# A change to a kernel

A Trainium2 kernel in raw Bass. Each change is traced through the code before it is run; then its result is given, and at the end why.

## The inputs

The reference program's inputs, by name, type and shape:

~~~text
x: float32 [625, 512]
src: int32 [10000]
dst: int32 [10000]
edge_attr_64: float32 [10000, 64]
edge_weight: float32 [10000]
node_vec1: float32 [625, 1]
L0_gnn_W_e: float32 [8, 512, 64]
L0_gnn_W_r: float32 [8, 512, 64]
L0_gnn_a: float32 [8, 320]
L0_ffn_w_gate: float32 [1408, 512]
L0_ffn_w_up: float32 [1408, 512]
L0_ffn_w_down: float32 [512, 1408]
L1_gnn_Wm: float32 [512, 256]
L1_gnn_bm: float32 [256]
L1_gnn_W1: float32 [512, 128]
L1_gnn_b1: float32 [128]
L1_gnn_gamma: float32 [128]
L1_gnn_beta: float32 [128]
L1_gnn_W2: float32 [128, 512]
L1_gnn_b2: float32 [512]
L1_ffn_gate_w: float32 [512, 8]
L1_ffn_W1: float32 [8, 512, 64]
L1_ffn_W2: float32 [8, 64, 512]
L1_ffn_W3: float32 [8, 512, 64]
L2_gnn_Ws: float32 [3, 576, 512]
L2_gnn_bs: float32 [3, 512]
L2_gnn_gammas: float32 [3, 512]
L2_gnn_betas: float32 [3, 512]
L2_ffn_Wg: float32 [512, 8]
L2_ffn_W1: float32 [8, 512, 64]
L2_ffn_b1: float32 [8, 64]
L2_ffn_W2: float32 [8, 64, 512]
L2_ffn_b2: float32 [8, 512]
L3_gnn_f_w1: float32 [64, 16]
L3_gnn_f_b1: float32 [16]
L3_gnn_f_w2: float32 [16, 16]
L3_gnn_f_b2: float32 [16]
L3_gnn_s1_w: float32 [4, 16, 512]
L3_gnn_s1_b: float32 [4, 512]
L3_gnn_b1_w: float32 [4, 16, 512]
L3_gnn_b1_b: float32 [4, 512]
L3_gnn_wq: float32 [4, 512, 512]
L3_gnn_bq: float32 [4, 512]
L3_gnn_wk: float32 [4, 512, 512]
L3_gnn_bk: float32 [4, 512]
L3_gnn_wv: float32 [4, 512, 512]
L3_gnn_bv: float32 [4, 512]
L3_gnn_wo: float32 [4, 512, 512]
L3_gnn_bo: float32 [4, 512]
L3_gnn_s2_w: float32 [4, 16, 512]
L3_gnn_s2_b: float32 [4, 512]
L3_gnn_b2_w: float32 [4, 16, 512]
L3_gnn_b2_b: float32 [4, 512]
L3_gnn_m_w1: float32 [4, 512, 512]
L3_gnn_m_b1: float32 [4, 512]
L3_gnn_m_w2: float32 [4, 512, 512]
L3_gnn_m_b2: float32 [4, 512]
L3_ffn_gate_w: float32 [8, 512]
L3_ffn_biases: float32 [8]
L3_ffn_w1: float32 [8, 512, 1024]
L3_ffn_w3: float32 [8, 512, 1024]
L3_ffn_w2: float32 [8, 1024, 512]
L3_ffn_sw1: float32 [512, 1024]
L3_ffn_sw3: float32 [512, 1024]
L3_ffn_sw2: float32 [1024, 512]
~~~

## The kernel

This version passes the check below. Parts that the changes do not touch are left out, as marked.

~~~python
from contextlib import ExitStack
import numpy as np
import concourse.bass as bass
from concourse import mybir
F32, F32R, BF16, I16, I32, U32 = (mybir.dt.float32, mybir.dt.float32r, mybir.dt.bfloat16,
                                  mybir.dt.int16, mybir.dt.int32, mybir.dt.uint32)
ALU, ACT, AX = mybir.AluOpType, mybir.ActivationFunctionType, mybir.AxisListType
N, E, D = 625, 10000, 512
P, NT = 125, 5
ET = E // P
GROUPS = ET // 4
CHUNKS = GROUPS // 2
PAIR_ROWS = 128 * 3053
K4 = D // 128
HEADS0, DH0 = 8, 64
# ... lines 16 to 18 left out
NEG = -1.0e30
BANK = 512
MAIN, TAIL = BANK, N - BANK
# ... lines 22 to 28 stand in the diff
ROWS_A_SLOT = 128
SPARE = 9
SLOTS_X = EXPERTS + SPARE
SHARED_0, ROUTED_0 = 0, NT
SHARED_1 = NT + 2 * SLOTS_X
LAST_UNIT = SHARED_1 + NT
# ... lines 35 to 41 stand in the diff
R_END = 4736
class Tally:
    def __init__(self, engine):
        self.engine, self.count = engine, {}
    def add(self, sem, n=1):
        self.count[sem.name] = self.count.get(sem.name, 0) + n
        return self.now(sem)
    def now(self, sem):
        return self.count.get(sem.name, 0)
# ... lines 51 to 90 left out
def bcast(row, at, n, parts):
    return row[bass.ds(at, n)].partition_broadcast(parts)
class Slot:
    def __init__(self, ap, filled, taken):
        self.ap, self.filled, self.taken = ap, filled, taken
class Slots:
    def __init__(self, slots, tally):
        self.slots, self.tally, self.turn = slots, tally, {"T": 0, "W": 0, "N": 0}
    def next(self, kind):
        s = self.slots[kind][self.turn[kind] % 2]
        self.turn[kind] += 1
        first = self.tally.count.get(s.filled.name, 0) == 0
        before = None if first else self.tally.now(s.filled)
        return s, self.tally.add(s.filled), before
    def skip(self, **kinds):
        for kind, n in kinds.items():
            for _ in range(n):
                self.next(kind)
    def align(self):
        self.turn = {"T": 0, "W": 0, "N": 0}
def program(nc, a, out, loops):
# ... lines 112 to 116 left out
            return t
    def sem(name):
        return ctx.enter_context(nc.semaphore(name))
# ... lines 120 to 125 stand in the diff
        X = sb("X", [128, NT, D])
        Y = sb("Y", [128, NT, D])
        HRT_LOW = passing("HRT_LOW", [128, 4, N + 1], F32R)
        XT = sb("XT", [128, K4 * N + 4])[:, 0:K4 * N].rearrange("p (c n) -> p c n", c=K4)
# ... lines 130 to 146 left out
        BR = sb("BR", [128, 3, D])
# ... lines 148 to 151 left out
        IOTA = sb("IOTA", [P, N], I16)
        ONES = sb("ONES", [128, 128])
# ... lines 154 to 174 left out
        U = sb("U", [P, NT, HEADS0])
# ... lines 176 to 178 left out
        BENT_SPARE = sb("BENT_SPARE", [P, N])
        VROW = sb("VROW", [96, N], BF16)
        PRODUCT = sb("PRODUCT", [128, HEADS0])
# ... lines 182 to 190 left out
        HOT0 = passing("HOT0", [128, NT, 4 * P], F32R)
        with nc.sbuf_tensor("AR_parts", [128, HR_], F32):
            HR = passing("HR", [128, NT, HEADS0, 2, DH0], F32R)
        with nc.sbuf_tensor("AR_hot", [128, 10192], F32):
            HOT1 = passing("HOT1", [128, NT, 4 * P], F32R)
# ... lines 196 to 198 left out
        def view(at, parts, *shape, dt=F32):
            n = 1
            for s in shape:
                n *= s
            words = n if dt in (F32, I32, U32) else (n + 1) // 2
            v = AR[0:parts, at:at + words]
            if dt != F32:
                v = v.bitcast(dt)[:, 0:n]
            if len(shape) == 1:
                return v
            names = "abc"[:len(shape)]
            return v.rearrange(f"p ({' '.join(names)}) -> p {' '.join(names)}",
                               **{k: s for k, s in zip(names[1:], shape[1:])})
        HT = view(HT_, 128, K4, N)
        XL = view(XL_, P, NT, D)
        HE = XL
        PT = view(PT_, P, NT, N)
# ... lines 216 to 218 left out
        GAIN, OFFSET = ([view(KT_ + 2 * D * t + D * r, P, D) for t in range(NT)] for r in range(2))
        KT = view(KT_, 128, HEADS3, N)
# ... lines 221 to 233 stand in the diff
        REST = G_ROWS[0:96, 0, :]
        NODE_ROWS = BENT_SPARE[0:96, :]
        KEY_PARTS = [THIRD[0:ET, 1024 + 64 * r:1087 + 64 * r].bitcast(BF16)[:, 0:P] for r in range(3)]
        KEY_REST = THIRD[0:ET, 1216:1216 + P]
        KEYS = view(17696, 96, 3, P, dt=BF16)
        TERMS = [WR[:, 1, k, :].rearrange("p (c n) -> p c n", c=K4) for k in range(3)]
        YF = Y[:, :, :].rearrange("p a b -> p (a b)")
# ... lines 241 to 243 left out
        ZB = YF[0:P, 2276:2532].bitcast(BF16)
# ... lines 245 to 254 left out
        TWICE = BR[0:1, 1:3, :].rearrange("p a b -> p (a b)")
# ... lines 256 to 275 left out
        TSC = [view(at, P, N * HEADS0) for at in (HR_ + 2 * NT * D, PT_)]
        BENT = [view(PT_ + 12250, P, N), BENT_SPARE[:, :]] + [
            MASK_FLAT[:, 1250 * b:1250 * (b + 1)].bitcast(F32) for b in range(2)]
        SP0 = [view(HT_ + 625 * b, P, N) for b in range(4)]
        PTS = [view(HR_ + 2 * NT * D + 5000 + 625 * b, P, NT, P) for b in range(2)]
        SG = [view(PT_ + 625 * b, 128, N) for b in range(2)]
        ROW = [view(PT_ + 1250 + 512 * b, P, D) for b in range(2)]
        MF = view(KT_, P, NT, 256)
        HB = view(V_, P, NT, 128)
        HBT = view(V_ + 640, 128, N)
        GE = [[view(PT_ + 512 * (2 * b + i), P, D) for i in range(2)] for b in range(2)]
        EMN = view(V_ + 1265, 64, N)
        EMB = view(V_ + 1890, 64, N)
        ZC = view(V_ + 1265, 16, N)
        EMR = view(KT_ + 1280, 64, N)
        COND4 = view(KT_ + 1905, 128, N)
        CT8 = view(V_, 8, N)
# ... lines 293 to 301 left out
        PS = ctx.enter_context(nc.psum_tensor("PS", [128, 8 * BANK], F32))
        slots = {}
        for kind, at, size in (("T", 0, BANK), ("W", 2 * BANK, 2 * BANK), ("N", 6 * BANK, BANK)):
            slots[kind] = [Slot(PS[:, at + k * size:at + (k + 1) * size], sem(f"filled_{kind}{k}"),
                                sem(f"taken_{kind}{k}")) for k in range(2)]
# ... lines 307 to 309 left out
        x_in, consts_in, index_in, arow_in, small_in = map(sem, (
            "x_in", "consts_in", "index_in", "arow_in", "small_in"))
# ... lines 312 to 316 left out
        start_done = sem("pool_constants")
        var_ready, rstd_ready = sem("var_ready"), sem("rstd_ready")
# ... lines 319 to 324 stand in the diff
        weighed_ready = sem("weighed_ready")
        scattered = sem("scores_scattered")
# ... lines 327 to 329 left out
        keys_ready, totals_ready = sem("keys_ready"), sem("totals_ready")
# ... lines 331 to 376 left out
        def loads(sp):
# ... lines 378 to 395 left out
            sp.dma_start(IDST[:, :], a["dst_p"].bitcast(U32)).then_inc(arow_in, 16)
            for b in range(2):
                sp.dma_start(TWICE.rearrange("p (h b d) -> p h b d", h=HEADS0, b=2)[:, :, b, :],
# ... lines 399 to 407 stand in the diff
                    sp.dma_start(ER[g % 4][lo:hi].rearrange("p a b -> p (a b)"),
                                 a["edge_attr"][lo:hi, 256 * g:256 * (g + 1)]).then_inc(edge_in[g % 4], 16)
            sp.wait_ge(clear_row_ready, 2)
            for b in range(2):
# ... lines 412 to 417 stand in the diff
                         .rearrange("p (a q) -> p a q", a=8),
                         FLAT[0].unsqueeze(1).broadcast_to([128, 8, 3053])).then_inc(scores_cleared, 16)
# ... lines 420 to 422 left out
            sp.dma_start(BI[:, :], bcast(a["biases"], 0, 8, P)).then_inc(small_in, 16)
# ... lines 424 to 427 left out
            sp.wait_ge(uv_ready, 1)
            load([mat(1, 0, "gate", 0), mat(1, 1, "up", 0), mat(1, 2, "down", 0)])
            sp.wait_ge(hr_split, NT)
# ... lines 431 to 433 left out
            for g in range(4, GROUPS + 1):
                if g < GROUPS:
# ... lines 436 to 467 left out
            sp.dma_start(EMN, bcast(a["noise"], 0, N, 64)).then_inc(noise_in, 16)
            load([mat(1, 0, "gate", 2), mat(1, 1, "up", 2), mat(1, 2, "down", 2)])
            sp.dma_start(ROWS, bcast(a["rows"], 0, R_END, P)).then_inc(rows_in, 16)
            load([(WR[:, 0, 0, 0:K4 * 256], a["Wm"]), (WR[:, 0, 1, 0:K4 * 128], a["W1"]),
                  (WR[:, 0, 2, 0:D], a["W2"])])
            load([mat(1, j, x) for j, x in enumerate(("e_W1", "e_W3", "e_W2"))])
# ... lines 474 to 481 left out
            def attention_biases(i):
                sp.dma_start(BR[0:P, 0:2, :], bcast(a["brow"], i * 3 * D, 2 * D, P).rearrange(
                    "p (a b) -> p a b", a=2)).then_inc(br_in, 16)
            def mlp_bias(i):
                sp.dma_start(BR[0:P, 2, :], bcast(a["brow"], i * 3 * D + 2 * D, D, P)).then_inc(br2_in, 16)
# ... lines 487 to 519 left out
            def shared_weights(u):
                for j, x in enumerate(("x_a", "x_b", "x_c")):
# ... lines 522 to 524 left out
            def expert_weights(e, u):
                for j, x in enumerate(("x_a", "x_b", "x_c")):
# ... lines 527 to 554 left out
        def _(pe):
            n = Tally("pe")
            psum = Slots(slots, n)
            mm = nc.tensor.matmul
            def fill(kind):
                s, _, before = psum.next(kind)
                if before is not None:
                    pe.wait_ge(s.taken, before)
                return s
# ... lines 564 to 567 left out
            def wide(s, parts, terms, lhs, rhs):
                for c0, c1 in ((0, MAIN), (MAIN, N)):
                    for k in range(terms):
                        last = mm(s.ap[0:parts, c0:c1], lhs(k), rhs(k)[:, c0:c1],
                                  start=(k == 0), stop=(k == terms - 1))
                last.then_inc(s.filled, 1)
            def narrow(s, cols, pairs):
                for k, (lhs, rhs) in enumerate(pairs):
                    last = mm(s.ap[0:P, 0:cols], lhs, rhs, start=(k == 0), stop=(k == len(pairs) - 1))
# ... lines 577 to 579 left out
            def turn_tile(t):
# ... lines 581 to 586 left out
                return s, n.now(s.filled)
# ... lines 588 to 593 left out
            def all_taken(kinds):
                for kind in kinds:
                    for s in slots[kind]:
                        pe.wait_ge(s.taken, n.now(s.filled))
            def project_wide(w, m):
                s = fill("W")
                wide(s, 128, K4, lambda k: w[:, k, 128 * m:128 * (m + 1)], lambda k: XT[:, k, :])
                return s, n.now(s.filled)
            def logits(xs, w):
                s = fill("N")
                for t in range(NT):
                    terms = [(x, k) for x in xs for k in range(K4)]
                    for j, (x, k) in enumerate(terms):
                        last = mm(s.ap[0:P, 8 * t:8 * t + 8], x[:, k, tile(t)], w[:, k, :],
                                  start=(j == 0), stop=(j == len(terms) - 1))
                last.then_inc(s.filled, 1)
            def project_narrow(w, t, cols=D, extra=()):
                s = fill("N")
                narrow(s, cols, list(extra) + [(XT[:, k, tile(t)], w[:, k, 0:cols]) for k in range(K4)])
                return s, n.now(s.filled)
# ... lines 614 to 620 left out
            mm(s.ap[0:ET, 0:1], ONES[0:1, 0:ET], SM[0:1, 1:2], start=True, stop=True).then_inc(s.filled, 1)
            s = fill("N")
            pe.wait_ge(keys_ready, 1)
            nc.tensor.transpose(s.ap[0:P, 0:ET], KEYT, ID[0:ET, 0:ET]).then_inc(s.filled, 1)
            transpose_y()
# ... lines 626 to 631 stand in the diff
                s = fill("T")
                if q == 0:
                    pe.wait_ge(keys_ready, 2)
                for k in range(4):
                    part, row = divmod(4 * q + k, 32)
                    last = mm(s.ap[0:P, P * k:P * (k + 1)], PICK[:, row:row + 1].broadcast_to([96, P]),
                              KEYS[:, part, :], start=True, stop=True)
                last.then_inc(s.filled, 1)
                return s, n.now(s.filled)
            def totals(i, marked):
# ... lines 642 to 644 left out
                for k in range(MARKS):
                    last = mm(s.ap[0:P, 4 * k:4 * k + 4], SAME[i % 2][:, k, :], CWP[:, MARKS * i + k, :],
                              start=True, stop=True)
                last.then_inc(s.filled, 1)
            for i in range(STEPS):
                marked = [keys_of_tiles(2 * i), keys_of_tiles(2 * i + 1)]
# ... lines 651 to 669 stand in the diff
                last = nc.tensor.transpose(s.ap[0:P, 16 * t:16 * (t + 1)], NODE_ROWS[0:16, tile(t)],
                                           ID[0:16, 0:16])
# ... lines 672 to 674 left out
            def zero(banks):
                for at, size in banks:
                    mm(PS[0:128, at:at + size], ZB[:, 0:128], ZB[:, 0:size], start=True,
                       stop=False, skip_group_check=True)
            def close(banks):
                for at, size in banks:
                    last = mm(PS[0:128, at:at + size], ZB[:, 0:128], ZB[:, 0:size], start=False,
                              stop=True, skip_group_check=True)
                last.then_inc(graph_filled, 1)
            def difference(m):
# ... lines 685 to 689 left out
                for k in range(NT):
                    for b in range(2):
                        last = mm(DIFF[m % 4], HOT[g % 2][0:P, k, tile(j)], HR[0:P, k, :, b, :],
                                  start=(k == 0 and b == 0), stop=(k == NT - 1 and b == 1))
                last.then_inc(diff_filled, 1)
            def edge_sums(e):
# ... lines 696 to 699 left out
                for part, rows, at in ((S1[g % PARTS][:, j, :], 128, 2), (S2[g % PARTS][:, j, 0:65], 65, 4)):
                    mm(PS[0:rows, at * BANK:at * BANK + MAIN], part, OD[e % HOTS][:, 0:MAIN],
                       start=False, stop=False, skip_group_check=True)
                    last = mm(PS[0:rows, (at + 1) * BANK:(at + 1) * BANK + TAIL], part,
# ... lines 704 to 706 left out
            pe.wait_ge(hr_split, NT)
# ... lines 708 to 725 left out
            def quantized(u):
                for k, (j, c, width) in enumerate(groups_of(u)):
                    g = fill("T")
                    pe.wait_ge(absw_ready, n.add(absw_ready))
                    mm(g.ap[:, 0:width], ONES[:, :], AW[u][k % 2][:, 0:width], start=True, stop=True)\
# ... lines 731 to 733 left out
            def left(u):
                if u == 0:
                    pe.wait_ge(uv_ready, 5)
# ... lines 737 to 741 left out
                for h in range(4):
                    last = mm(s.ap[:, P * h:P * (h + 1)], SPREAD[:, 4 * q + h, :],
                              HRT[4 * q + h][:, tile(t)].bitcast(F32), start=True, stop=True)
                last.then_inc(s.filled, 1)
                left_at.append((s, n.now(s.filled)))
            def raw(k):
# ... lines 748 to 754 left out
                for c0, c1 in ((0, MAIN), (MAIN, N)):
                    for b in range(2):
                        mm(RAW[:, c0:(c1 + 1) // 2 * 2], LEFT[:, u % 2, b, h % 4, :],
                           HRT[h][:, c0:(c1 + 1) // 2 * 2], start=(b == 0), stop=False)
                    last = mm(RAW[:, c0:c1], PICK[:, h:h + 1].broadcast_to([96, P]), VROW[:, c0:c1],
# ... lines 760 to 775 left out
            for k in range(HEADS_ALL):
# ... lines 777 to 786 left out
                for c in range(NT):
                    last = mm(o.ap[0:P, DH0 * h:DH0 * (h + 1)], PTS[k % 2][:, c, :],
                              HE[:, c, DH0 * h:DH0 * (h + 1)], start=(c == 0), stop=(c == NT - 1))
# ... lines 790 to 800 left out
            def part(s, w, m, t0, t1):
                for k in range(K4):
                    last = mm(by_tile(s)[:, t0:t1, :], w[:, k, 128 * m:128 * (m + 1)],
                              XT[:, k, P * t0:P * t1].rearrange("p (c n) -> p c n", n=P),
# ... lines 805 to 807 left out
            def two_projections(turns, wa, ma, wb, mb):
# ... lines 809 to 822 left out
                return b_, n.now(b_.filled)
            def modulation(t):
                s = fill("W")
                for q in range(2):
                    last = mm(s.ap[0:P, D * q:D * (q + 1)], CONDR[:, tile(t)], MODR[:, q, :],
                              start=True, stop=True)
                last.then_inc(s.filled, 1)
            def down(t, w, chunks):
                o = fill("N")
                for m, chunk in enumerate(chunks):
                    if t == 0:
                        copied(chunk)
                    last = mm(o.ap[0:P, :], HT[:, m, tile(t)], w[:, m, :],
# ... lines 836 to 883 left out
            for k in range(NT):
                pe.wait_ge(moved[k][0].taken, moved[k][1])
                for s, f in sides:
                    for c0, c1 in ((0, MAIN), (MAIN, N)):
                        last = mm(s.ap[0:128, c0:c1], MF[:, k, 128 * (f % 2):128 * (f % 2 + 1)],
# ... lines 889 to 891 left out
            for f in range(2):
                s = fill("W")
                wide(s, 128, NT, lambda k: MF[:, k, 128 * f:128 * (f + 1)], lambda k: PT[:, k, :])
# ... lines 895 to 903 left out
            def second(t, turned_hidden):
# ... lines 905 to 907 left out
                mm(s.ap[0:P, :], HBT[:, tile(t)], w_2, start=False, stop=True).then_inc(s.filled, 1)
# ... lines 909 to 1038 left out
            def scores(h):
                for t in range(NT):
                    s = fill("W")
                    wide(s, P, 1, lambda k: HT[:, h, tile(t)], lambda k: KT[:, h, :])
            def turn_probs(h, t):
# ... lines 1044 to 1049 left out
                return s, n.now(s.filled)
# ... lines 1051 to 1057 left out
            def values(h, moved, between):
# ... lines 1059 to 1061 left out
                for k in range(NT):
                    v_ = V[:, k, 128 * h:128 * (h + 1)]
                    one = mm(main.ap[:, 0:MAIN], v_, PTH[h % 2][:, k, 0:MAIN], start=(k == 0), stop=(k == NT - 1))
                    two = mm(rest.ap[:, 0:TAIL], v_, PTH[h % 2][:, k, MAIN:N], start=(k == 0), stop=(k == NT - 1))
# ... lines 1066 to 1069 left out
            for i in loops:
# ... lines 1071 to 1111 left out
                hidden = [(s, n.now(s.filled)) for s in slots["W"]]
# ... lines 1113 to 1128 left out
            logits([XT], WG[:, 2])
# ... lines 1130 to 1140 left out
            def stationary(k, c):
                if is_shared(k):
                    return XT[:, c, tile((k - SHARED_0) if k < ROUTED_0 else (k - SHARED_1))]
                return XGT[(k - ROUTED_0) // 2 % 2][:, c, :]
            def gate(k):
# ... lines 1146 to 1150 left out
                for c in range(K4):
                    last = mm(bank(2 + k % 2, rows_of(k)), stationary(k, c), w[:, c, :],
                              start=(c == 0), stop=(c == K4 - 1))
                last.then_inc(gate_filled, 1)
            def up(k):
# ... lines 1156 to 1158 left out
                for c in range(K4):
                    last = mm(bank(4 + k % 2, rows_of(k)), stationary(k, c), w[:, c, :],
# ... lines 1161 to 1169 left out
            def down(k):
# ... lines 1171 to 1184 left out
                for c in range(K4):
                    last = mm(bank(6 + n % 2, rows), HTX[k % 2][:, c, 0:rows], w[:, c, :],
# ... lines 1187 to 1189 left out
            def ranks():
# ... lines 1191 to 1194 left out
                mm(PS[0:P, at:at + 8 * NT], ABOVE, picks, start=True, stop=False, skip_group_check=True)
                for t in range(NT - 1):
                    mm(PS[0:P, at + 8 * (t + 1):at + 8 * NT], ONES[0:P, 0:P],
                       picks[:, t:t + 1, :].broadcast_to([P, NT - 1 - t, 8]),
                       start=False, stop=(t == NT - 2), skip_group_check=True)
                for t in range(NT):
                    last = mm(PS[0:128, at + 64:at + 72], ONES[0:P, 0:128], picks[:, t, :],
# ... lines 1202 to 1223 left out
        def _(act):
            n = Tally("act")
            psum = Slots(slots, n)
            fn = nc.scalar.activation
            def take(kind):
                s, k, _ = psum.next(kind)
                act.wait_ge(s.filled, k)
                return s
            def tile(t):
                return slice(P * t, P * (t + 1))
            for rows, name in ((SRC_ROWS, "src_p"), (DST_ROWS, "dst_p"), (WEIGHT_ROWS, "edge_weight")):
                act.dma_start(rows, a[name].rearrange("p e -> (p e)").rearrange("(m q) -> m q", q=P))\
                   .then_inc(index_in, 16)
            act.dma_start(MODW[:, 1:3, :], bcast(a["arow"], 0, 2 * D, 128).rearrange(
                "p (a b) -> p a b", a=2)).then_inc(arow_in, 16)
            act.dma_start(MODW[:, 0, :], bcast(a["arow"], 2 * D, D, 128)).then_inc(arow_in, 16)
            act.dma_start(BR[:, 0, :], bcast(a["arow"], 4 * D, D, 128)).then_inc(arow_in, 16)
            def transpose_y():
                for t in range(NT):
                    s = take("T")
                    fn(XT[:, :, tile(t)], s.ap[:, 0:4 * P].rearrange("p (c n) -> p c n", c=K4), ACT.Copy)\
# ... lines 1245 to 1247 left out
            act.wait_ge(s.taken, k)
            fn(EXP_ROWS, WEIGHT_ROWS, ACT.Exp, bias=SM[0:ET, 3:4]).then_inc(exp_ready, 1)
# ... lines 1250 to 1274 stand in the diff
                    act.wait_ge(ids_in[g // 2 % 2], 32 * (g // 4 + 1))
                if q >= 4:
                    act.wait_ge(from_ready, q - 3)
                fn(APART[q % 4], IDB[g // 2 % 2][0:P, 0, 500 * (g % 2):500 * (g % 2 + 1)], ACT.Abs,
                   bias=NODE[:, 1, k:k + 1]).then_inc(apart_ready, 1)
            def from_hot(q):
                act.wait_ge(apart_ready, q + 1)
# ... lines 1282 to 1287 stand in the diff
                act.wait_ge(diff_filled, m + 1)
# ... lines 1289 to 1297 stand in the diff
                if g == 2:
                    act.wait_ge(uv_ready, 2)
                    for r in (1, 2):
                        fn(VROW[32 * r:32 * (r + 1), :], REST[32 * r:32 * (r + 1), :], ACT.Copy)\
                            .then_inc(row_part_ready, 1)
                if g == 4:
                    act.wait_ge(uv_ready, 3)
# ... lines 1305 to 1313 stand in the diff
                            act.wait_ge(onehot_used, 4 * (g - PARTS + 1))
                        fn(S1[g % PARTS][:, :, 0:64], ER[g % 4], ACT.Copy).then_inc(high_ready, 1)
                    if k == 2:
                        act.wait_ge(edge_read, g + 1)
                        fn(S1[g % PARTS][:, :, 64:128], ERR[b], ACT.Copy).then_inc(middle_ready, 1)
                    if k == 4:
                        act.wait_ge(last_ready, g + 1)
                        fn(S2[g % PARTS][:, :, 0:64], ERR[b], ACT.Copy).then_inc(low_ready, 1)
# ... lines 1322 to 1327 left out
            for t in range(NT):
                for rows in (HRT_LOW, HRT_HIGH):
                    s = take("T")
                    if t == 0:
                        fn(rows[:, :, N:N + 1], s.ap[:, 0:4].unsqueeze(2), ACT.Copy, scale=0.0)
                    fn(rows[:, :, tile(t)], s.ap[:, 0:4 * P].rearrange("p (h n) -> p h n", h=4), ACT.Copy)\
                        .then_inc(s.taken, 1)
            act.wait_ge(graph_filled, 1)
            fn(EA1[:, :], PS[:, 2 * BANK:2 * BANK + N], ACT.Copy)
            fn(EA2[0:65, :], PS[0:65, 4 * BANK:4 * BANK + N], ACT.Copy).then_inc(graph_taken, 1)
            done = [0]
            def quantized(u, late=False):
# ... lines 1340 to 1347 left out
                act.wait_ge(loaded[(u + 1) % 2], n.now(loaded[(u + 1) % 2]) + 48)
                magnitudes(0)
                for k, (j, c, width) in enumerate(groups):
# ... lines 1351 to 1355 left out
                    fn(SCL[u][k % 2][:, 0:width], s.ap[:, 0:width], ACT.Copy, bias=1e-5, scale=1.0 / 128)\
# ... lines 1357 to 1364 left out
            def left(u):
# ... lines 1366 to 1368 left out
                if u == 0:
                    act.wait_ge(hot_built, NT * GROUPS)
                if u >= 2:
                    act.wait_ge(raw_filled, 4 * (u - 1))
                fn(LEFT[:, u % 2, 0, :, :], s.ap[:, 0:4 * P].rearrange("p (h n) -> p h n", h=4), ACT.Copy)\
                    .then_inc(scaled_ready, 1)
            def bent(k):
# ... lines 1376 to 1379 left out
                fn(BENT[k % 4], SP0[k % 4], ACT.Relu, bias=U[:, t, h:h + 1]).then_inc(bent_ready, 1)
# ... lines 1381 to 1386 left out
            def turned_head(k):
                act.wait_ge(heads_turned, k + 1)
                fn(PTS[k % 2], TURNED[:, :, 0:P], ACT.Copy).then_inc(heads_taken, 1)
# ... lines 1390 to 1396 left out
            act.wait_ge(uv_ready, 5)
# ... lines 1398 to 1413 left out
            for s in slots["N"]:
                act.wait_ge(s.filled, n.now(s.filled))
# ... lines 1416 to 1425 left out
            def turned_row(t):
                s = take("T")
                fn(XT[:, :, tile(t)], s.ap[:, 0:4 * P].rearrange("p (c n) -> p c n", c=K4), ACT.Copy)\
# ... lines 1429 to 1444 left out
            for c in range(NT):
                s = take("W")
                fn(PT[:, c, :].rearrange("p (c n) -> p c n", c=NT),
                   s.ap[0:P, 0:640].rearrange("p (c n) -> p c n", c=NT)[:, :, 0:P], ACT.Copy)\
# ... lines 1449 to 1454 left out
            for f in (2, 3, 0, 1):
                s = take("W")
                fn(HT[:, f, :], s.ap[:, 0:N], ACT.Copy).then_inc(s.taken, 1)
# ... lines 1458 to 1485 left out
            for t in range(NT):
                s = take("T")
                fn(CT8[:, tile(t)], s.ap[0:8, 0:P], ACT.Copy).then_inc(s.taken, 1)
# ... lines 1489 to 1493 left out
            for l in range(3):
                for f in range(K4):
                    s = take("W")
                    fn(HT[:, f, :], s.ap[:, 0:N], ACT.Copy).then_inc(s.taken, 1)
# ... lines 1498 to 1509 left out
            def turned_inner(t):
                s = take("T")
                fn(HT[:, :, tile(t)], s.ap[:, 0:4 * P].rearrange("p (c n) -> p c n", c=K4), ACT.Copy)\
                    .then_inc(s.taken, 1)
            transpose_y()
            fn(CONDR[:, :], COND4, ACT.Copy).then_inc(cond_rounded, 1)
            def round_weights(j, rows_in_):
                act.wait_ge(rows_in_, n.add(rows_in_, 64))
                fn(MODR[:, :, :], MODW[:, j:j + 2, :], ACT.Copy).then_inc(mod_rounded, 1)
            def modulation(t):
                s = take("W")
                fn(GAIN[t], s.ap[0:P, 0:D], ACT.Copy, bias=1.0)
                fn(OFFSET[t], s.ap[0:P, D:2 * D], ACT.Copy).then_inc(s.taken, 1)
# ... lines 1523 to 1549 left out
            def turned_probs(h):
                for t in range(NT):
                    s = take("W")
                    fn(PTH[h % 2][:, :, tile(t)], by_tile(s)[0:P], ACT.Copy).then_inc(s.taken, 1)
            for i in loops:
# ... lines 1555 to 1563 left out
                for h in range(HEADS3):
# ... lines 1565 to 1567 left out
                    fn(SHARE[h % 2].rearrange("p (c n) -> p c n", c=NT), by_tile(s), ACT.Copy).then_inc(s.taken, 1)
# ... lines 1569 to 1589 left out
            def turned_copy(n, dst, rows):
                act.wait_ge(turned, n + 1)
                fn(dst[:, :, 0:rows], bank(n % 2, 128, K4 * rows).rearrange("p (c n) -> p c n", c=K4),
                   ACT.Copy).then_inc(turned_taken, 1)
# ... lines 1594 to 1597 left out
            for k in range(LAST_UNIT + 1):
# ... lines 1599 to 1612 left out
                if k and not is_shared(k - 1) and (k - 1 - ROUTED_0) % 2 == 1:
# ... lines 1614 to 1617 left out
                    fn(YO[s % 2], bank(6 + sum_of(k - 1) % 2, ROWS_A_SLOT), ACT.Copy).then_inc(sum_copied, 1)
        @block.gpsimd
        def _(pool):
            n = Tally("pool")
            g = nc.gpsimd
            g.memset(ONES[:, :], 1.0).then_inc(start_done, 1)
# ... lines 1624 to 1639 left out
            pool.wait_ge(arow_in, 96)
            pool.wait_ge(loaded[0], 32)
            for k, (w, r) in enumerate(((0, MODW[:, 1, :]), (1, BR[:, 0, :]), (0, MODW[:, 2, :]))):
# ... lines 1643 to 1663 left out
            for m in range(ET + LEAD):
                if m < ET:
                    add_sums(m)
                if m >= LEAD:
                    put_scores(m - LEAD)
            def signed(u):
                for k, (j, c, width) in enumerate(groups_of(u)):
# ... lines 1671 to 1733 left out
            for s in range(SPARE):
                for u in range(2):
                    for j, x in enumerate(("x_a", "x_b", "x_c")):
# ... lines 1737 to 1752 left out
        def _(dve):
            n = Tally("dve")
            psum = Slots(slots, n)
            v = nc.vector
            def take(kind):
                s, k, _ = psum.next(kind)
                dve.wait_ge(s.filled, k)
                return s
# ... lines 1761 to 1784 left out
            def add_to_stream(t, s, scalar=None, dst=X):
# ... lines 1786 to 1791 left out
                dve.wait_ge(s.taken, n.now(s.filled))
# ... lines 1793 to 1796 left out
            v.memset(CWP[:, :, 0:1], 1.0)
            v.memset(KEYS, 0.0)
# ... lines 1799 to 1804 stand in the diff
            step(v.tensor_copy(KEY_PARTS[0], KEYT))
            step(v.tensor_tensor(KEY_REST, KEYT, KEY_PARTS[0], ALU.subtract))
            s = take("N")
            v.reduce_max(SM[0:1, 2:3], s.ap[0:1, 0:ET], AX.X).then_inc(s.taken, 1)
            dve.wait_ge(s.taken, n.now(s.filled))
# ... lines 1810 to 1822 left out
            last.then_inc(keys_ready, 1)
# ... lines 1824 to 1826 left out
            dve.wait_ge(s.taken, n.now(s.filled))
# ... lines 1828 to 1835 left out
            dve.wait_ge(s.taken, n.now(s.filled))
# ... lines 1837 to 1841 left out
            dve.wait_ge(arow_in, 96)
            v.tensor_copy(FS[:, 1, :], IDST[:, :])
            def mark(i):
# ... lines 1845 to 1852 left out
                dve.wait_ge(s.taken, n.now(s.filled))
# ... lines 1854 to 1857 left out
            def total(i):
                at = slice(MARKS * i, MARKS * (i + 1))
                s = take("W")
                found = s.ap[0:P, 0:4 * MARKS].rearrange("p (m c) -> p m c", c=4)
                step(v.tensor_reduce(FS[:, 5, at], found[:, :, 1:4], AX.X, ALU.add))
                v.tensor_scalar(CW[0:P, at, 0], found[:, :, 0], 1.0, None, ALU.add).then_inc(s.taken, 1)
                dve.wait_ge(s.taken, n.now(s.filled))
                v.tensor_tensor(CW[0:P, at, 1], FS[:, 5, at], FS[:, 0, at], ALU.add).then_inc(totals_ready, 1)
            def node_terms(k):
# ... lines 1867 to 1870 left out
                    return
                part = [UVT[:, j, :].rearrange("p (c h) -> p c h", c=K4) for j in range(3)]
# ... lines 1873 to 1878 stand in the diff
                    total(i - 1)
                if 5 <= i < 8:
# ... lines 1881 to 1883 left out
                t = i - NT
                s, k, _ = psum.next("N")
# ... lines 1886 to 1893 stand in the diff
                    dve.wait_ge(ids_in[g // 2 % 2], 32 * (g // 4 + 1))
                dve.wait_ge(from_ready, q + 1)
# ... lines 1896 to 1901 stand in the diff
            def scored(m):
                dve.wait_ge(weighed_ready, m + 1)
# ... lines 1904 to 1919 left out
            def high_rest(g):
                if g < GROUPS:
# ... lines 1922 to 1924 left out
            def middle_rest(g):
                if g < GROUPS:
                    dve.wait_ge(middle_ready, g + 1)
# ... lines 1928 to 1934 stand in the diff
            dve.wait_ge(weights_used, 1)
# ... lines 1936 to 1942 stand in the diff
                dve.wait_ge(sums_in, 64 * (t + 1))
                one, two = SUMS_IN
                v.tensor_tensor(CNT[:, t, :], one[:, :, 0], two[:, :, 0], ALU.add)
                v.tensor_tensor(G[:, t, :], one[:, :, 1], two[:, :, 1], ALU.add).then_inc(sums_merged, 1)
            for g in range(GROUPS + 1):
                m = 4 * (g - 1)
# ... lines 1949 to 1955 stand in the diff
                    v.tensor_tensor(REST[64:96, :], REST[64:96, :], VROW[64:96, :], ALU.subtract)\
                     .then_inc(uv_ready, 1)
# ... lines 1958 to 1968 left out
                merge(g - (GROUPS + 1 - NT))
# ... lines 1970 to 1974 left out
            step(v.tensor_scalar(UP[:, :, :, 1], U[:, :, :], -0.8, None, ALU.mult))
            for lo in (0, DH0):
                rows = slice(lo, lo + DH0)
                v.tensor_tensor(
                    SPREAD[rows, :, :].rearrange("p h (b d) -> p h b d", b=2),
                    ID[rows, rows].unsqueeze(1).unsqueeze(1).broadcast_to([DH0, HEADS0, 2, DH0]),
                    PRODUCT[rows, :].unsqueeze(2).unsqueeze(3).broadcast_to([DH0, HEADS0, 2, DH0]),
                    ALU.mult).then_inc(uv_ready, 1)
# ... lines 1983 to 1990 left out
            def quantized(u):
                for k, (j, c, width) in enumerate(groups_of(u)):
# ... lines 1993 to 2025 left out
            def add_heads(t):
# ... lines 2027 to 2035 left out
                dve.wait_ge(s.taken, n.now(s.filled))
# ... lines 2037 to 2129 left out
            def hidden(t):
# ... lines 2131 to 2133 left out
                dve.wait_ge(s.taken, n.now(s.filled))
# ... lines 2135 to 2177 left out
            def shares(first):
                step(v.tensor_copy(TW[:, :, 3:5], I8[:, :, 0:2]))
                numbers = CS[0:P, C_I8:C_I8 + 8].unsqueeze(1).broadcast_to([P, NT, 8])
                for r, z in enumerate((M8, LG)):
# ... lines 2182 to 2186 left out
            def logits():
# ... lines 2188 to 2190 left out
                dve.wait_ge(s.taken, n.now(s.filled))
# ... lines 2192 to 2212 left out
            dve.wait_ge(b.taken, n.now(b.filled))
# ... lines 2214 to 2217 left out
            for m in range(2, K4):
# ... lines 2219 to 2222 left out
                dve.wait_ge(c.taken, n.now(c.filled))
# ... lines 2224 to 2259 left out
            dve.wait_ge(s.taken, n.now(s.filled))
# ... lines 2261 to 2288 left out
            for t in range(NT + 1):
                if t < NT:
                    if t >= 2:
                        dve.wait_ge(y_ready, n.now(y_ready))
# ... lines 2293 to 2412 left out
            def seats():
                dve.wait_ge(ranks_ready, 1)
                rank = PS[0:P, 7 * BANK:7 * BANK + 8 * NT].rearrange("p (t e) -> p t e", t=NT)
                total = PS[0:128, 7 * BANK + 64:7 * BANK + 72]
# ... lines 2417 to 2556 left out
~~~

## The check

Each version is built for the chip and then run in the instruction-level simulator with its race detector on. The run must end, and the outputs must be finite and agree with the reference within bounds. A version can fail by a data race, a semaphore race, a deadlock, NaN or inf, wrong values, a read of memory that it has not written, or a refusal by the build. The simulator fills memory that was never written with NaN and refuses most reads of bytes that still belong to an earlier tile.

## Change 1, to the kernel above

~~~diff
--- before.py
+++ after.py
@@ -22,7 +22,7 @@
 MAGIC = 12582912.0
 STEPS = 10
 MARKS = ET // STEPS
-LEAD = 24
+LEAD = 20
 SCORES_AHEAD = 8
 WIDE_ROWS = (0, 112, P)
 EXPERTS = 8
@@ -35,7 +35,7 @@
 RING = 14
 HOTS = 4
 PARTS = 3
-ROWS_FILL = STEPS // 2 + 1
+ROWS_FILL = STEPS // 2
 C_ID, C_TRI, C_I8, C_FREQ, C_SHIFT, C_FRAC, C_DUMP, C_SEL = 0, 128, 253, 261, 262, 263, 264, 265
 C_END = C_SEL + D
 R_BM, R_B1, R_G1, R_BE1, R_B2, R_G2, R_BE2, R_FB1 = 0, 256, 384, 512, 640, 1152, 2688, 4224
@@ -120,6 +120,7 @@
     pair_scores = nc.dram_tensor("pair_scores", [PAIR_ROWS, HEADS0], F32, kind="Internal").ap()
     pair_sums = [nc.dram_tensor(f"pair_sums_{b}", [PAIR_ROWS, 2], F32, kind="Internal").ap()
                  for b in range(2)]
+    short_ids = nc.dram_tensor("short_ids", [2, E], I16, kind="Internal").ap()
     x_slots = nc.dram_tensor("x_slots", [ROWS_A_SLOT * SLOTS_X, D], F32, kind="Internal").ap()
     y_slots = nc.dram_tensor("y_slots", [ROWS_A_SLOT * SLOTS_X, D], F32, kind="Internal").ap()
     with ctx:
@@ -221,13 +222,14 @@
         V = view(V_, P, NT, D)
         PRB = view(PR_, P, NT, N)
         ROWS = view(PR_, P, R_END)
-        HOT = [HOT0, HOT1]
-        IDB = [view(12696 + 2000 * b, 128, 2, 1000, dt=I32) for b in range(2)]
+        HOT = [HOT1, HOT0]
+        IDB = [view(12696 + 1000 * b, 128, 2, 1000, dt=I16) for b in range(2)]
         APART = [view(16696 + 250 * b, P, 4 * P, dt=BF16) for b in range(4)]
         SAME = [view(500 * b, P, MARKS, P, dt=BF16) for b in range(2)]
         THIRD = WR[:, 0, 2, :]
         SRC_ROWS, DST_ROWS = (THIRD[0:ET, P * i:P * (i + 1)].bitcast(I32) for i in range(2))
         WEIGHT_ROWS, KEYT, EXP_ROWS = (THIRD[0:ET, P * i:P * (i + 1)] for i in range(2, 5))
+        SHORT_IDS = THIRD[0:ET, 1344:1344 + P].bitcast(I16).rearrange("p (a b) -> p a b", a=2)
         V3 = THIRD[:, 640:1024].rearrange("p (c n) -> p c n", c=K4)
         FROM = [THIRD[0:P, 1024 + 250 * b:1274 + 250 * b].bitcast(BF16) for b in range(4)]
         Z = [WR[0:P, 0, 1, D * b:D * (b + 1)] for b in range(4)]
@@ -319,6 +321,7 @@
         y_ready = sem("y_ready")
         uv_ready, hr_split = sem("uv_ready"), sem("hr_split")
         terms_ready, row_part_ready = sem("terms_ready"), sem("row_part_ready")
+        short_ids_ready, short_ids_out = sem("short_ids_ready"), sem("short_ids_out")
         ids_in = [sem(f"edge_ids_in_{b}") for b in range(2)]
         apart_ready, from_ready, hot_built = sem("apart_ready"), sem("from_ready"), sem("hot_built")
         diff_filled, diff_taken, score_ready = sem("diff_filled"), sem("diff_taken"), sem("score_ready")
@@ -399,9 +402,8 @@
                              bcast(a["arow"], 3 * D, D, 1).rearrange("p (h d) -> p h d", d=DH0))\
                   .then_inc(arow_in, 16)
             def edge_ids(j):
-                for r, name in enumerate(("src_p", "dst_p")):
-                    ids = a[name].rearrange("p e -> (p e)")
-                    sp.dma_start(IDB[j % 2][:, r, :], bcast(ids, 1000 * j, 1000, 128))\
+                for r in range(2):
+                    sp.dma_start(IDB[j % 2][:, r, :], bcast(short_ids[r], 1000 * j, 1000, 128))\
                       .then_inc(ids_in[j % 2], 16)
             def edge_rows(g):
                 for lo, hi in zip(WIDE_ROWS, WIDE_ROWS[1:]):
@@ -412,6 +414,11 @@
                 sp.dma_start(pair_sums[b].rearrange("(p q) c -> p (q c)", p=128)
                              .rearrange("p (a q) -> p a q", a=2),
                              FLAT[1].unsqueeze(1).broadcast_to([128, 2, 3053])).then_inc(sums_cleared, 16)
+            sp.wait_ge(short_ids_ready, 1)
+            for r in range(2):
+                sp.dma_start(short_ids[r].rearrange("(m q) -> m q", q=P), SHORT_IDS[:, r, :])\
+                  .then_inc(short_ids_out, 16)
+            sp.wait_ge(short_ids_out, 32)
             edge_ids(0)
             edge_ids(1)
             sp.dma_start(pair_scores.rearrange("(p q) h -> p (q h)", p=128)
@@ -626,6 +633,12 @@
             s = fill("N")
             pe.wait_ge(exp_ready, n.add(exp_ready))
             nc.tensor.transpose(s.ap[0:P, 0:ET], EXP_ROWS, ID[0:ET, 0:ET]).then_inc(s.filled, 1)
+            s = fill("N")
+            pe.wait_ge(arow_in, 96)
+            for h in range(HEADS0):
+                last = mm(s.ap[:, h:h + 1], TWICE[:, 128 * h:128 * (h + 1)], ONES[0:1, 0:1],
+                          start=True, stop=True)
+            last.then_inc(s.filled, 1)
             weights(0, 2)
             we, wr = wm(0, 0), wm(0, 1)
             def keys_of_tiles(q):
@@ -651,19 +664,14 @@
                 if i:
                     totals(i - 1, before)
                 before = marked
+                if i == STEPS - 1:
+                    pe.wait_ge(uv_ready, 1)
+                    rows = fill("W")
+                    wide(rows, 96, K4, lambda k: V3[:, k, :], lambda k: XT[:, k, :])
+                    rows_at = n.now(rows.filled)
                 project_narrow(wr if i < NT else we, i % NT)
             totals(STEPS - 1, before)
-            pe.wait_ge(uv_ready, 1)
-            rows = fill("W")
-            wide(rows, 96, K4, lambda k: V3[:, k, :], lambda k: XT[:, k, :])
-            rows_at = n.now(rows.filled)
             weights_done()
-            s = fill("N")
-            pe.wait_ge(arow_in, 96)
-            for h in range(HEADS0):
-                last = mm(s.ap[:, h:h + 1], TWICE[:, 128 * h:128 * (h + 1)], ONES[0:1, 0:1],
-                          start=True, stop=True)
-            last.then_inc(s.filled, 1)
             s = fill("N")
             pe.wait_ge(rows.taken, rows_at)
             for t in range(NT):
@@ -1250,25 +1258,12 @@
             n.add(exp_ready)
             psum.skip(N=2)
             transpose_y()
+            s = take("N")
+            fn(PRODUCT[:, :], s.ap[:, 0:HEADS0], ACT.Copy).then_inc(s.taken, 1)
             for t in range(NT):
                 s = take("N")
                 fn(HR[0:P, t, :, 0, :], s.ap[0:P, :].rearrange("p (h d) -> p h d", d=DH0), ACT.Copy)
                 fn(Y[0:P, t, :], s.ap[0:P, :], ACT.Copy).then_inc(s.taken, 1)
-            for t in range(NT):
-                s = take("N")
-                fn(HE[:, t, :], s.ap[0:P, :], ACT.Copy).then_inc(s.taken, 1)
-            psum.skip(T=ET // 4, W=STEPS)
-            s = take("W")
-            fn(NODE_ROWS, s.ap[0:96, 0:N], ACT.Copy)
-            fn(VROW[:, :], s.ap[0:96, 0:N], ACT.Copy).then_inc(s.taken, 1)
-            act.wait_ge(s.taken, n.now(s.filled))
-            s = take("N")
-            fn(PRODUCT[:, :], s.ap[:, 0:HEADS0], ACT.Copy).then_inc(s.taken, 1)
-            s = take("N")
-            fn(U[:, :, :], s.ap[0:P, 0:16 * NT].rearrange("p (t c) -> p t c", t=NT)[:, :, 8:16], ACT.Copy)\
-                .then_inc(s.taken, 1)
-            act.wait_ge(s.taken, n.now(s.filled))
-            act.wait_ge(uv_ready, 1)
             def apart(q):
                 g, k = divmod(q, NT)
                 if k == 0 and g % 2 == 0:
@@ -1282,6 +1277,28 @@
                 if q >= 4:
                     act.wait_ge(hot_built, q - 3)
                 fn(FROM[q % 4], APART[q % 4], ACT.Relu, bias=1.0, scale=-1.0).then_inc(from_ready, 1)
+            act.wait_ge(start_done, 9)
+            act.wait_ge(keys_ready, 2)
+            for t in range(NT):
+                if t == NT - 1:
+                    psum.skip(T=ET // 4, W=STEPS - 1)
+                    s = take("W")
+                    fn(NODE_ROWS, s.ap[0:96, 0:N], ACT.Copy)
+                    fn(VROW[:, :], s.ap[0:96, 0:N], ACT.Copy).then_inc(s.taken, 1)
+                    act.wait_ge(s.taken, n.now(s.filled))
+                    psum.skip(W=1)
+                s = take("N")
+                fn(HE[:, t, :], s.ap[0:P, :], ACT.Copy).then_inc(s.taken, 1)
+                if t < 4:
+                    apart(t)
+                    from_hot(t)
+            apart(4)
+            from_hot(4)
+            s = take("N")
+            fn(U[:, :, :], s.ap[0:P, 0:16 * NT].rearrange("p (t c) -> p t c", t=NT)[:, :, 8:16], ACT.Copy)\
+                .then_inc(s.taken, 1)
+            act.wait_ge(s.taken, n.now(s.filled))
+            act.wait_ge(uv_ready, 1)
             def magnitude(m):
                 if not 0 <= m < ET:
                     return
@@ -1289,9 +1306,8 @@
                 if m >= 4:
                     act.wait_ge(score_ready, m - 3)
                 fn(Z[m % 4], DIFF[m % 4], ACT.Abs).then_inc(diff_taken, 1)
-            act.wait_ge(start_done, 9)
             act.wait_ge(weights_used, 1)
-            apart(0)
+            apart(NT)
             for g in range(GROUPS):
                 b = g % 2
                 m = 4 * (g - 1)
@@ -1305,9 +1321,10 @@
                     fn(VROW[64:96, :], REST[64:96, :], ACT.Copy).then_inc(row_part_ready, 1)
                 for k in range(NT):
                     q = NT * g + k
-                    if q + 1 < NT * GROUPS:
+                    if NT < q + 1 < NT * GROUPS:
                         apart(q + 1)
-                    from_hot(q)
+                    if g:
+                        from_hot(q)
                     if k == 0:
                         act.wait_ge(edge_in[g % 4], 32 * (g // 4 + 1))
                         if g >= PARTS:
@@ -1799,6 +1816,8 @@
             step(v.memset(V3, 0.0))
             dve.wait_ge(start_done, 9)
             dve.wait_ge(index_in, 48)
+            v.tensor_copy(SHORT_IDS[:, 0, :], SRC_ROWS)
+            v.tensor_copy(SHORT_IDS[:, 1, :], DST_ROWS).then_inc(short_ids_ready, 1)
             v.scalar_tensor_tensor(KEYT, SRC_ROWS, float(N), DST_ROWS, ALU.mult, ALU.add).then_inc(keys_ready, 1)
             v.reduce_max(SM[0:ET, 0:1], WEIGHT_ROWS, AX.X).then_inc(layer_ready, 1)
             dve.wait_ge(keys_ready, 1)
@@ -1873,6 +1892,7 @@
                 for r in range(3):
                     v.tensor_tensor(V3[:, :, 32 * r:32 * r + 8], part[2], part[1], ALU.add)
                 v.tensor_tensor(V3[:, :, 8:16], part[0], part[1], ALU.subtract).then_inc(uv_ready, 1)
+            psum.skip(N=1)
             for i in range(STEPS):
                 mark(i)
                 if i:
@@ -1886,8 +1906,6 @@
                 dve.wait_ge(s.taken, k)
                 v.tensor_tensor(HR[0:P, t, :, 1, :], Y[0:P, t, :].rearrange("p (h d) -> p h d", d=DH0),
                                 HR[0:P, t, :, 0, :].bitcast(F32), ALU.subtract).then_inc(hr_split, 1)
-            total(STEPS - 1)
-            psum.skip(N=NT + 2, W=1)
             def hot(q):
                 g, k = divmod(q, NT)
                 if k == 0 and g % 2 == 0:
@@ -1896,6 +1914,13 @@
                 v.scalar_tensor_tensor(
                     HOT[g % 2][0:P, k, :], IDB[g // 2 % 2][0:P, 1, 500 * (g % 2):500 * (g % 2 + 1)],
                     NODE[:, 0, k:k + 1], FROM[q % 4], ALU.is_equal, ALU.subtract).then_inc(hot_built, 1)
+            v.memset(ZB, 0.0)
+            for k in range(4):
+                hot(k)
+            psum.skip(W=1)
+            total(STEPS - 1)
+            hot(4)
+            psum.skip(N=NT + 1)
             def weighed(m):
                 dve.wait_ge(diff_taken, m + 1)
                 v.tensor_tensor(Z[m % 4], Z[m % 4], MODW[0:P, 0, :], ALU.mult).then_inc(weighed_ready, 1)
@@ -1928,7 +1953,7 @@
                     v.tensor_tensor(ERR[g % 2], ERR[g % 2], S1[g % PARTS][:, :, 64:128], ALU.subtract)\
                      .then_inc(last_ready, 1)
             def hots(g, ks):
-                if g < GROUPS:
+                if 0 < g < GROUPS:
                     for k in ks:
                         hot(NT * g + k)
             dve.wait_ge(start_done, 9)
@@ -1936,7 +1961,6 @@
             dve.wait_ge(apart_ready, 1)
             for b in range(PARTS):
                 v.memset(S2[b][:, :, 64:65], 1.0)
-            v.memset(ZB, 0.0)
             def merge(t):
                 if not 0 <= t < NT:
                     return
@@ -1949,7 +1973,7 @@
                 hots(g, (0, 1))
                 high_rest(g)
                 if g == 1:
-                    dve.wait_ge(slots["W"][STEPS % 2].taken, ROWS_FILL)
+                    dve.wait_ge(slots["W"][(STEPS - 1) % 2].taken, ROWS_FILL)
                     v.tensor_tensor(REST, NODE_ROWS, VROW[:, :], ALU.subtract).then_inc(uv_ready, 1)
                 if g == 3:
                     dve.wait_ge(row_part_ready, 2)
~~~

### Trace

1. The hunks, in order.
- `LEAD` 24 to 20; `ROWS_FILL` 6 to 5.
- New DRAM tensor `short_ids` [2, E] int16.
- `HOT` swapped to `[HOT1, HOT0]`; `IDB` int16 at words 12696 + 1000b; new `SHORT_IDS` in `THIRD` words 1344..1469.
- New semaphores `short_ids_ready`, `short_ids_out`.
- SP: `edge_ids` reads `short_ids`; the store of `SHORT_IDS` precedes it.
- PE: the `PRODUCT` N fill moves before `weights(0, 2)`; the `rows` W fill moves into i = 9.
- ACT: the `PRODUCT` take moves up; `apart`/`from_hot` 0..3 move between the `HE` copies and 4 behind the last one; the group loop skips them.
- DVE: two copies into `SHORT_IDS`; `psum.skip(N=1)`; `memset(ZB)` and `hot(0..4)` move up; `hots` skips g = 0; the `REST` wait changes slot.

2. W turns. ET = 80, STEPS = 10, GROUPS = 20. PE order: `totals(0..8)` are turns 0..8, `rows` turn 9, `totals(9)` turn 10. Turn 9 is slot 1, whose fills are turns 1, 3, 5, 7, 9, so fill 5. DVE waits on `slots["W"][(STEPS - 1) % 2].taken, ROWS_FILL`, which is slot 1, value 5, raised by ACT's `VROW` copy. ACT does `skip(W=9)`, a take, `skip(W=1)`. DVE does `total(0..8)`, `skip(W=1)`, `total(9)`. All three engines count 11 turns.

3. N turns. PE: `PRODUCT`, ten `project_narrow`, the `U` fill, 12 in all. ACT takes 1 + 5 + 5 + 1 = 12 in that order. DVE: `skip(N=1)`, five `psum.next("N")`, `skip(N=NT + 1)`, also 12; it was 5 + 7 before. The moved PE block keeps `pe.wait_ge(arow_in, 96)` ahead of its read of `TWICE`.

4. Is there a cycle through ACT's early `apart`? `apart(0)` needs `ids_in[0]` = 32. SP issues those DMAs after `short_ids_out` 32, after `short_ids_ready`, which DVE raises after `index_in` 48. Those three loads are ACT's first instructions, so nothing in this chain needs a later ACT step. `from_hot(4)` waits `hot_built` 1, and DVE's `hot(0..3)` need `from_ready` 1..4, raised at t = 0..3. DVE's `total(9)` needs W turn 10. PE issues that after `project_narrow` at i = 9, whose slot was last filled at i = 7 and taken at ACT's t = 2. The `U` fill waits `rows.taken` 5, raised at t = 4 before the last `HE` copy. No cycle forms among these waits.

5. Counts in the group loop. `apart` runs for 0..4 early, 5 at `apart(NT)`, and 6..99 under `NT < q + 1 < 100`: each once, in order. `from_hot` runs 0..4 early, then 5..99. `apart(5)` waits `from_ready` 2; `apart(6)` writes `APART[2]` after `from_ready` 3; `from_hot(99)` waits `apart_ready` 100 and `hot_built` 96. `hot_built` still ends at `NT * GROUPS` = 100.

6. The `short_ids` round trip. Ids below N = 625 fit int16. `SHORT_IDS` is 125 words, 250 int16, [80, 2, 125], and the DRAM view `(m q) -> m q` is [80, 125]. Both sides of both DMAs are int16, so SP needs no cast. The Trainium skill, in "DMA: Bandwidth & Descriptors", says a DMA reading what another wrote must wait for its full completion count. `sp.wait_ge(short_ids_out, 32)` does that, with only two DMAs on that semaphore. `IDB` now spans words 12696..14696, below `APART` at 16696.

7. Does the first copy into `SHORT_IDS[:, 0, :]` lack a signal? It carries no increment, but the second copy follows on DVE's queue and raises `short_ids_ready`. The two write disjoint halves, at int16 elements 0..125 and 125..250, an element-aligned start. SP reads only after that increment. `SRC_ROWS` and `DST_ROWS` are read after `dve.wait_ge(index_in, 48)`.

8. Overlap of `SHORT_IDS`. `KEY_REST` ends at word 1341, so these two are disjoint. `FROM[1]` is words 1274..1524 on partitions 0..124 and covers 1344..1469. `from_hot(1)` writes it after `apart_ready` 2, which follows `ids_in[0]` 32, which follows `short_ids_out` 32. The store's read of `SHORT_IDS` is finished by then.

9. Early `FROM[0]`, words 1024..1274, overlaps `KEY_PARTS` and `KEY_REST`. The removed block put the U take and `act.wait_ge(uv_ready, 1)` ahead of every `apart`; the new guard is `act.wait_ge(keys_ready, 2)`. `last.then_inc(keys_ready, 1)` comes after the printed uses of `KEY_PARTS`, and PE reads `KEYS` after that same value. What lines 1810 to 1822 do with the parts is left out. `FROM[0..3]` start at word 1024, where `V3` ends, so PE's `rows` read is untouched.

10. Early `APART`, words 16696..17696. `KEYS` starts at 17696, so PE's key matmuls read other bytes. `SAME` ends at word 1000. ACT now writes `APART` while the `HE` and projection work runs. The offsets `XL_`, `HT_` and `PT_` are left out, so an overlap with `HE` cannot be computed.

11. Early `hot(0..4)` writes `HOT[0]`, now `HOT1`, before `dve.wait_ge(weights_used, 1)`. `HOT1` is allocated behind `AR_hot` of 10192 words and holds 2500 words, so 10192..12692 if that spacer starts at `AR`'s base, below `IDB` at 12696. What `HOT0` lies over is left out; it is first written at g = 1, after the `weights_used` wait. PE indexes `HOT[g % 2]` with the same list, so writer and reader agree. `hot` reads `NODE`, and `dve.wait_ge(start_done, 9)` comes earlier on DVE; ACT's wait for 9 moved ahead of `apart(0)`.

12. Early `v.memset(ZB, 0.0)`. `ZB` is words 2276..2532 of `YF`, inside Y tile 4 (2048..2560). The preceding DVE instruction, `hr_split` for t = 4, reads `Y[0:P, 4, :]`. ACT's write of that tile is closed by `dve.wait_ge(s.taken, k)`. PE's `transpose_y` reads lie earlier still, since the projections need `XT`. What remains is a read followed by a write on one engine with no wait between. The Trainium skill, in "VectorE: DVE Perf Modes", warns about same-engine read-after-write and says the next op starts only once the pipe has emptied. Here the subtract's inputs are consumed before the memset writes. The waits on `weights_used` and `apart_ready` that stood before the memset did not name `hr_split` in the printed lines. PE's `zero` reads `ZB` after `pe.wait_ge(hr_split, NT)`, which precedes the memset; lines 708 to 725 are left out.

13. `LEAD` = 20. The loop runs m = 0..99, with `add_sums` 0..79 and `put_scores` 0..79. `put_scores(0)` is issued four steps earlier; its body and waits are left out. ACT's early `NODE_ROWS` and `VROW` copies read slot W1 after `filled` 5, and DVE reads them after `taken` 5.

14. Weighing. Slot turns, semaphore values and aliases that can be computed all agree, and no fault is certain on the printed lines. Possible faults rank as follows: a race report on the `ZB` memset against the adjacent Y read, then an unseen alias under `HOT1` or `APART`. The riskiest new access that can be closed is ACT's early write of `FROM` over `SHORT_IDS` and the key parts, closed by `sp.wait_ge(short_ids_out, 32)` and `act.wait_ge(keys_ready, 2)`. The forecast is a pass, with a data race as the main alternative.

Verdict before the run: it passes the check (chance of passing: 66 in 100).

### Result

The version failed with a data race.

~~~text
RaceCondition: Single-core race (core 0)
WRITE(Y) without proper synchronization with prior op READ(Y) which is DVE instruction #210, but this WRITE is only synchronized with DVE instructions through #208.
Prior Instruction I-12464 : DVE TensorTensor wait:S[taken_N1]>=5 out=[dt.float32r@HR_set+4160:[[5120, 125], [128, 8], [1, 64]]] in=[dt.float32@Y_set+2048:[[2560, 125], [1, 512]], dt.float32@HR_set+4096:[[5120, 125], [128, 8], [1, 64]]] op=AluOpType.subtract  update:S[hr_split]++1
Current Instruction I-12465 : DVE Memset out=[dt.uint32@Y_set+2276:[[2560, 125], [1, 256]]] mode=Const constant=0 
~~~

## Trying a fix

Steps 12 and 14 named this pair: I-12465, the `ZB` memset, overwrites `Y` that I-12464, DVE #210, reads; its synchronization reaches only #208. Moving the memset set it off. It needs completion of all five subtracts, hence `hr_split` at `NT`, immediately before it.

~~~diff
--- before.py
+++ after.py
@@ -1915,4 +1915,5 @@
                     HOT[g % 2][0:P, k, :], IDB[g // 2 % 2][0:P, 1, 500 * (g % 2):500 * (g % 2 + 1)],
                     NODE[:, 0, k:k + 1], FROM[q % 4], ALU.is_equal, ALU.subtract).then_inc(hot_built, 1)
+            dve.wait_ge(hr_split, NT)
             v.memset(ZB, 0.0)
             for k in range(4):
~~~

The five subtracts precede the wait on DVE and each raises `hr_split` by one, so the value 5 is reachable without a cycle and closes the read of `Y` before the memset. No slot turn or memory size changes. The remaining risk is a second race among the early `HOT1`, `APART` or `FROM` writes, or in left-out waits tied to `LEAD`, that the first report hid. A pass is more likely. Chance of passing: 77 in 100.

The patched version passed the check.

The pass confirms that a wait on `hr_split` closes the reported pair, and no race behind it was reported; the patched version was not run on a chip. It cures the fault and keeps the early memset. "It needs completion of all five subtracts" is too wide: only the fifth reads bytes under `ZB`. No other printed place needs mending.

## Why change 1 failed

The message shows the rule: a write after a read on DVE needs a wait or an explicit drain; DVE's queue order is not enough. Before the change, `total(STEPS - 1)` stood between, and its `dve.wait_ge(s.taken, n.now(s.filled))` on a later DVE instruction likely covered the read.

Harm on a chip is not settled: the Trainium skill, in "VectorE: DVE Perf Modes", measures stale data for same-engine read-after-write, and this pair is a write after a read.

The trace in hindsight. Step 12 found the exact pair and closed it wrongly: "Here the subtract's inputs are consumed before the memset writes." It took the pipe flush between DVE ops for an ordering. The cited page warns that this gap is not a fence and that an op that is not held starts earlier.

Of the waits that used to stand between the subtract and the memset, the step examined only those on `weights_used` and `apart_ready`. It never listed what left with `total(STEPS - 1)`: the printed self-wait `dve.wait_ge(s.taken, n.now(s.filled))`, and `step(v.tensor_reduce(...))`, whose helper `step` is in left-out lines and may hold another.

Step 14's "no fault is certain on the printed lines" was false, since no wait is printed between `.then_inc(hr_split, 1)` and `v.memset(ZB, 0.0)`. The counts in steps 2, 3, 5, 6 and 8 recount correctly. The second suspicion, an alias under `HOT1` or `APART`, stands unchanged in the patched version, and the check reported nothing there.

To carry over. When a raw Bass change moves a write into an aliased view (here `ZB` inside `Y`) earlier on the same engine, find the last reader of those bytes on each engine and require, before the write, a wait on that reader's completion or, where the reader is a compute instruction, on a later compute instruction of its engine, or, where the reader is a compute instruction of the writing engine, an explicit drain. Also list the self-waits inside any block that moved out from between them.
